# A change to a kernel

A Trainium2 kernel in raw Bass. Each change is traced through the code before it is run; then its result is given, and at the end why.

## The inputs

From the reference program:

~~~python
kernel_name = 'mk_vit_tower_d1_tok_img1024_r4_26cbeb'
~~~

The reference program's inputs, by name, type and shape:

~~~text
x: float32 [32, 3, 112, 112]
L0_tok_W: float32 [256, 768]
L0_tok_b: float32 [256]
L0_attn_w_attn: float32 [256, 768]
L0_attn_w_proj: float32 [256, 256]
L0_attn_lambda_q1: float32 [8]
L0_attn_lambda_q2: float32 [8]
L0_attn_lambda_k1: float32 [8]
L0_attn_lambda_k2: float32 [8]
L0_attn_gamma: float32 [16]
L0_ffn_Wg: float32 [16, 256]
L0_ffn_We_gate: float32 [16, 128, 256]
L0_ffn_We_up: float32 [16, 128, 256]
L0_ffn_We_down: float32 [16, 256, 128]
L0_ffn_Ws_gate: float32 [512, 256]
L0_ffn_Ws_up: float32 [512, 256]
L0_ffn_Ws_down: float32 [256, 512]
L0_ffn_Wsg: float32 [1, 256]
~~~

## The kernel

This version passes the check below. Parts that the changes do not touch are left out, as marked.

~~~python
from contextlib import ExitStack
import concourse.bass as bass
from concourse import mybir
F32 = mybir.dt.float32
F32R = mybir.dt.float32r
BF16 = mybir.dt.bfloat16
I32 = mybir.dt.int32
U32 = mybir.dt.uint32
ALU = mybir.AluOpType
ACT = mybir.ActivationFunctionType
AX = mybir.AxisListType
IMAGES, S, D, PIX = 32, 49, 256, 768
TOK = IMAGES * S
TT = 2 * S
NT = TOK // TT
WTP = 3
KP = PIX // 128
KD = D // 128
HP = 8
VW = 34
VN = 64
SLOT = 64
JT = SLOT + S
IC = JT + 1
NVX = 3
PARTS = 6
QPART = (0, 0, 1, 1, 0, 2)
KPART = (0, 1, 0, 1, 2, 0)
GI = 8
GRP = GI * S
NGRP = TOK // GRP
HALVES = 2 * IMAGES
NQK = 4 * NGRP
FIRST_QK = 6
E, TOPK, HID, SH_HID = 16, 2, 128, 512
BLK = 128
BX = 8
NBLK = (TOK * TOPK + E * (BLK - 1)) // BLK
ROW = D + 1
PADROW = 1 << 20
SH = 8 * S
NSH = TOK // SH
SB = SH_HID // 128
EGU = E * KD * 2 * HID
WE = EGU + E * D
SGU = SB * KD * 2 * HID
WSH = SGU + SB * D
STG = 1024
WSTG = 512
YG = 2
EPS = 1e-5
LAMBDA_INIT = 0.8 - 0.6
BIG = -1e30
C_ID = 0
C_UP = C_ID + 128
C_ONE = C_UP + 128
C_SEL = C_ONE + 128
C_MASK = C_SEL + 128
C_RESET = C_MASK + S
C_IOTA = C_RESET + E * NT
C_BLK = C_IOTA + E
C_TOK = C_BLK + NBLK
C_END = C_TOK + TOPK * NT
# ... lines 64 to 78 left out
def build(nc, xt, wt, tb, wa, wp, gam, lam, wg, we, wsh, cst, out):
    ctx = ExitStack()
    with ctx:
        V, A, T, G, SP = nc.vector, nc.scalar, nc.tensor, nc.gpsimd, nc.sync
        def sem(name):
            return ctx.enter_context(nc.semaphore(name))
        def bc(ap, shape):
            return ap.broadcast_to(shape)
        slots_x = nc.dram_tensor("slots_x", (NBLK * BLK, ROW), F32, kind="Internal").ap()
        picked = nc.dram_tensor("picked", (TOPK * TOK, D), F32, kind="Internal").ap()
# ... lines 89 to 91 left out
            def __init__(self, start, end):
                self.at, self.end = start, end
            def take(self, name, shape, dt=F32):
                size = 2 if dt == BF16 else 4
                for n in shape[1:]:
                    size *= n
                t = nc.alloc_sbuf_tensor_at(name, shape, dt, offset=self.at)
                self.at += (size + 31) // 32 * 32
                assert self.at <= self.end, (name, self.at - self.end)
                return t
# ... lines 102 to 132 left out
        ea = early.take
# ... lines 134 to 169 left out
        rs1 = [ea(f"rs1{n}", [TT, 1]) for n in range(2)]
        parts = ea("parts", [128, 4, 3, GRP], BF16)
        rest = ea("rest", [128, GRP])
        smax = [ea(f"smax{n}", [128, 8]) for n in range(2)]
        Sm = [ea(f"Sm{n}", [128, 4, 2, SLOT]) for n in range(2)]
        fc = Zone(early.at, ceiling)
        xr = [fc.take(f"xr{n}", [128, KP, TT]) for n in range(2)]
        x_h = [fc.take(f"x_h{n}", [128, KP, TT], F32R) for n in range(2)]
        PT = [ea(f"PT{n}", [JT, 4, IC]) for n in range(2)]
        on = ea("on", [128, 2, 8, 16])
        att = [ea(f"att{n}", [128, 2, HP, 16]) for n in range(2)]
        sq = ea("sq", [128, 2 * HP, 16])
        ao = ea("ao", [128, 2, HP, 16])
        aT_h = ea("aT_h", [128, 2, 2, S], F32R)
        aT_l = ea("aT_l", [128, 2, 2, S], F32R)
        assert fc.at <= early.at
        raw = [ea(f"raw{n}", [128, 2, 8, 17]) for n in range(2)]
        rz = [ea(f"rz{n}", [128, 2, 4, 2]) for n in range(2)]
        ms = ea("ms", [128, 2 * HP])
        ms2 = ea("ms2", [128, 2 * HP])
        rr = ea("rr", [128, 2 * HP])
        st2 = ea("st2", [TT, 6])
        mv2 = ea("mv2", [TT, 2])
        ve2 = ea("ve2", [TT, 1])
        rs2 = ea("rs2", [TT, 1])
        h2T = ea("h2T", [128, KD, TT])
        late = Zone(shared.at, ceiling)
        la = late.take
        we_h = la("we_h", [128, EGU], F32R)
        we_raw = Zone(late.at, ceiling).take("we_raw", [128, EGU])
        we_l = la("we_l", [128, EGU], F32R)
        sgl = la("sgl", [128, SH])
        hs = la("hs", [128, SH])
        hs_h = [la(f"hs_h{n}", [128, SB, SH], F32R) for n in range(2)]
        hs_l = [la(f"hs_l{n}", [128, SB, SH], F32R) for n in range(2)]
# ... lines 205 to 237 left out
        bank = [ctx.enter_context(nc.psum_tensor(f"bank{n}", [128, 512], F32)) for n in range(4)]
        pair = ctx.enter_context(nc.psum_tensor("pair", [128, 2, 512], F32))
        bank += [pair[:, n, :] for n in range(2)]
        bank += [ctx.enter_context(nc.psum_tensor(f"bank{n}", [128, 512], F32)) for n in (6, 7)]
# ... lines 242 to 248 left out
        pool_init = sem("pool_init")
# ... lines 250 to 255 left out
        hn_done, hn_turned, hT_hi, hT_lo = sem("hn_done"), sem("hn_turned"), sem("hT_hi"), sem("hT_lo")
        wa_hi, wa_lo, wp_g, wp_hi, wp_lo = sem("wa_hi"), sem("wa_lo"), sem("wp_g"), sem("wp_hi"), sem("wp_lo")
        lam_a, lam_b, lam_c, lam_d, lam_e = (sem(f"lam_{n}") for n in "abcde")
        v_made, v_kept = sem("v_made"), sem("v_kept")
        qk_made, part0, rest1, part1, part2 = (sem(n) for n in ("qk_made", "part0", "rest1", "part1", "part2"))
        q_stacked, k_stacked = ([sem(f"{m}_stacked{n}") for n in range(2)] for m in "qk")
        vx_made = sem("vx_made")
        scored, maxed, centred, turned, exped, weighed = (
            sem(n) for n in ("scored", "maxed", "centred", "turned", "exped", "weighed"))
        raw_kept, rz_done, on_done, att_done = (
            sem(n) for n in ("raw_kept", "rz_done", "on_done", "att_done"))
        sq_done, ms_done, ms2_done, rr_done = (sem(n) for n in ("sq_done", "ms_done", "ms2_done", "rr_done"))
        ao_done, ao_turned, aT_hi, aT_lo, projected = (
            sem(n) for n in ("ao_done", "ao_turned", "aT_hi", "aT_lo", "projected"))
        h2_done, st2_done, mv2_done, ve2_done, rs2_done = (
            sem(n) for n in ("h2_done", "st2_done", "mv2_done", "ve2_done", "rs2_done"))
        hn2_done, hn2_turned, h2T_done, h2T_hi, h2T_lo = (
            sem(n) for n in ("hn2_done", "hn2_turned", "h2T_done", "h2T_hi", "h2T_lo"))
        gated, logit_done = sem("gated"), sem("logit_done")
        topped = sem("topped")
# ... lines 276 to 291 left out
        def need(eng, s, value):
            if isinstance(value, int) and value <= 0:
                return
            eng.wait_ge(s, value)
        NG, NS = EGU // STG, WSH // WSTG
        DOWN_LAG = 5
        NU = NSH * SB
        assert NU == NT and NG * 2 == NU
        def pipeline(eng, steps, count, mod, lead, lag, peel, begin=None):
            def turn(b, q):
                if begin and q == 0:
                    begin(b)
                for ahead, step in steps:
                    if isinstance(b, int) and not 0 <= b + ahead < count:
                        continue
                    step(b + ahead, (q + ahead) % mod)
# ... lines 308 to 314 left out
        def blocks(eng, steps, begin=None):
            pipeline(eng, steps, NBLK, BX, 2, 2, BX, begin)
        def shared_expert(eng, gate_up, down, split=None):
            for u in range(NU + DOWN_LAG):
                if u < NU:
                    gate_up(u // SB, u % SB, u)
                    if split and u % 2 == 0:
                        split(u // 2)
                if u >= DOWN_LAG:
                    down(u - DOWN_LAG)
        QK_STEP = {7: 0, 8: 1, 9: 2, 10: 3, 13: 4, 14: 5}
        def tile_at(u, lag):
            t, r = divmod(u - lag, 4)
            return t if r == 0 and 0 <= t < NT else None
        def image_at(u, lag):
            i, r = divmod(u - lag, 2)
            return i if r == 0 and 0 <= i < IMAGES else None
        def product_at(u, lag):
            n, r = divmod(u - lag + 4 * FIRST_QK, 4)
            return n if r == 0 and FIRST_QK <= n < NQK else None
        LAST = 4 * (NT - 1) + 24
        def images_of(where):
            return where[:, 0:GI * (S + 1)].rearrange("p (a s) -> p a s", a=GI)[:, :, 0:S]
        def stacks(g):
            return 192 * (g // 2 + 1)
# ... lines 340 to 342 left out
            def load_x(i):
                need(sp, x_lo, i - 1)
                need(sp, x_hi, i - 1)
                sp.dma_start(xr[i % 2][:].rearrange("p k t -> p (k t)"), xt[i * 128:(i + 1) * 128, :]).then_inc(x_in[i % 2], 16)
# ... lines 347 to 391 left out
            def load_block(b):
                if b >= BX:
                    sp.wait_ge(b_turned, b - BX + 1)
                    sp.wait_ge(id_kept, b - BX + 1)
                sp.dma_start(bx[b % BX][:], slots_x[b * BLK:(b + 1) * BLK, :]).then_inc(bx_in[b % BX], 16)
# ... lines 397 to 409 left out
                    sp.dma_start(yt[g][:, k], picked[row0:row0 + YG * TT, :].rearrange("(t p) d -> p t d", t=YG)).then_inc(y_in[g], 16)
            for g in range(NT // YG):
                sp.wait_ge(fin_done, YG * (g + 1))
                sp.dma_start(out[g * YG * TT:(g + 1) * YG * TT, :].rearrange("(t p) d -> p t d", t=YG),
                             h[:, g * YG:(g + 1) * YG, :]).then_inc(fin_out, 16)
            sp.wait_ge(fin_out, 16 * NT // YG)
        @block.gpsimd
        def _(pool):
            G.memset(eps_1[:], EPS).then_inc(pool_init, 1)
            G.memset(half_neg[:], -0.5).then_inc(pool_init, 1)
            G.memset(eps_sq[:], 16.0 * EPS).then_inc(pool_init, 1)
            G.memset(pad[:, 0:D], 0.0).then_inc(pool_init, 1)
            G.memset(pad[:].bitcast(U32)[:, D:ROW], PADROW).then_inc(pool_init, 1)
            G.memset(woff[:], 0).then_inc(pool_init, 1)
            for n in range(2):
                G.memset(raw[n][:], 1.0).then_inc(pool_init, 1)
            for n in range(NVX):
                G.memset(vx[n][:], 0.0).then_inc(pool_init, 1)
            for n in range(2):
                G.memset(Sm[n][:, :, :, S:SLOT], BIG).then_inc(pool_init, 1)
            def split_lo(i):
                pool.wait_ge(x_hi, i + 1)
                need(pool, embedded, i - 1)
                G.tensor_tensor(x_l[i % 2][:], xr[i % 2][:], x_h[i % 2][:].bitcast(F32), ALU.subtract).then_inc(x_lo, 1)
            def h_inverse_root(i):
                b = i % 2
                pool.wait_ge(h_aggr, i + 1)
                need(pool, hn_done, i - 1)
                G.tensor_tensor(ve1[b][:], mv1[b][:, 1:2], eps_1[0:TT, :], ALU.add).then_inc(h_var, 1)
                pool.wait_ge(h_var, i + 1)
                G.tensor_tensor(rs1[b][:], ve1[b][:], half_neg[0:TT, 0:1], ALU.pow).then_inc(h_root, 1)
            def part_2(n):
                pool.wait_ge(part1, n + 1)
                G.tensor_tensor(parts[:, n % 4, 2, :], rest[:], parts[:, n % 4, 1, :], ALU.subtract).then_inc(part2, 1)
            def step(i):
                if i == 0:
                    split_lo(0)
                    split_lo(1)
                if i - 1 in QK_STEP:
                    part_2(QK_STEP[i - 1])
                if i + 2 < NT:
                    split_lo(i + 2)
                if i < NT:
                    h_inverse_root(i)
            def normalise(i):
                b = i % 2
                pool.wait_ge(rz_done, i + 1)
                need(pool, att_done, i)
                G.tensor_tensor(on[:].rearrange("p b m d -> p (b m) d"), raw[b][:].rearrange("p b m n -> p (b m) n")[:, :, 0:16],
                                bc(rz[b][:].rearrange("p b m j -> p (b m j)").unsqueeze(2), [128, 2 * HP, 16]), ALU.mult).then_inc(on_done, 1)
            def difference(i):
                pool.wait_ge(on_done, i + 1)
                o4 = on[:].rearrange("p b (m j) d -> p (b m) j d", j=2)
                need(pool, ao_done, i // 2 - 1)
                G.tensor_tensor(att[i // 2 % 2][:, i % 2], o4[:, :, 1, :], o4[:, :, 0, :], ALU.add).then_inc(att_done, 1)
            def att_of(t):
                return att[t % 2][:].rearrange("p i h d -> p (i h) d")
            def squares(t):
                pool.wait_ge(att_done, 2 * t + 2)
                need(pool, ms_done, t)
                G.tensor_tensor(sq[:], att_of(t), att_of(t), ALU.mult).then_inc(sq_done, 1)
            def head_norm(t):
                pool.wait_ge(ms_done, t + 1)
                G.tensor_tensor(ms2[:], ms[:], eps_sq[:], ALU.add).then_inc(ms2_done, 1)
                pool.wait_ge(ms2_done, t + 1)
                need(pool, ao_done, t)
                G.tensor_tensor(rr[:], ms2[:], half_neg[:], ALU.pow).then_inc(rr_done, 1)
                pool.wait_ge(rr_done, t + 1)
                need(pool, ao_turned, t)
                G.tensor_tensor(ao[:].rearrange("p i h d -> p (i h) d"), att_of(t),
                                bc(rr[:].unsqueeze(2), [128, 2 * HP, 16]), ALU.mult).then_inc(ao_done, 1)
            def h2_inverse_root(t):
                pool.wait_ge(mv2_done, t + 1)
                need(pool, hn2_done, t)
                G.tensor_tensor(ve2[:], mv2[:, 1:2], eps_1[0:TT, :], ALU.add).then_inc(ve2_done, 1)
                pool.wait_ge(ve2_done, t + 1)
                G.tensor_tensor(rs2[:], ve2[:], half_neg[0:TT, 0:1], ALU.pow).then_inc(rs2_done, 1)
            def h2_low(t):
                pool.wait_ge(h2T_hi, t + 1)
                tok = slice(t * TT, (t + 1) * TT)
                G.tensor_tensor(hn2T_l[:, :, tok], h2T[:], hn2T_h[:, :, tok].bitcast(F32), ALU.subtract).then_inc(h2T_lo, 1)
            padx = slots_x.rearrange("(n p r) d -> n p r d", p=128, r=5)
            def pad_rows(n):
                G.dma_start(padx[n:n + 1].rearrange("a p r d -> (a p) r d"), pad[:].unsqueeze(1).broadcast_to([128, 5, ROW])).then_inc(padded, 16)
            def slot(u):
                if (i := image_at(u, 4)) is not None:
                    normalise(i)
                    difference(i)
                if (t := tile_at(u, 7)) is not None:
                    squares(t)
                if (t := tile_at(u, 9)) is not None:
                    head_norm(t)
                if (t := tile_at(u, 14)) is not None:
                    h2_inverse_root(t)
                if (t := tile_at(u, 19)) is not None:
                    h2_low(t)
                if (n := product_at(u, 4)) is not None:
                    part_2(n)
                if u % 6 == 5 and u // 6 < NT // 2:
                    pad_rows(u // 6)
                if 54 <= u < 54 + 2 * NS and u % 2 == 0:
                    n = u // 2 - 27
                    pool.wait_ge(wsh_hi, n + 1)
                    cols = slice(n * WSTG, (n + 1) * WSTG)
                    G.tensor_tensor(wsh_l[:, cols], wsh_raw[:, cols], wsh_h[:, cols].bitcast(F32), ALU.subtract).then_inc(wsh_lo, 1)
# ... lines 515 to 533 left out
            def keep_id(b):
                q = b % BX
                pool.wait_ge(bx_in[q], 16 * (b // BX + 1))
                need(pool, by_out[q], 16 * (b // BX))
                G.tensor_copy(bid[q][:], bx[q][:].bitcast(U32)[:, D:ROW]).then_inc(id_kept, 1)
            ID_LEAD = 4
# ... lines 540 to 550 left out
        def _(act):
            A.preload_act_table_set("natural_log_exp_and_others")
            def split_x(i):
                act.wait_ge(x_in[i % 2], 16 * (i // 2) + 16)
                need(act, embedded, i - 1)
                A.activation(x_h[i % 2][:], xr[i % 2][:], ACT.Copy).then_inc(x_hi, 1)
            for n in range(WTP):
                k = slice(n * KP // WTP, (n + 1) * KP // WTP)
                if n == 0:
                    split_x(0)
                act.wait_ge(wt_in[n], 16)
                A.activation(wt_h[:, k], wraw[:].rearrange("p (k n) -> p k n", k=KP)[:, k], ACT.Copy).then_inc(wt_hi, 1)
            def keep_hT(i):
                act.wait_ge(hn_turned, i + 1)
                A.activation(hT_h[:, :, 2 * i:2 * i + 2, 0:S],
                             bank[4 + i % 2][:, 0:KD * TT].rearrange("p (k a s) -> p k a s", k=KD, a=2), ACT.Copy).then_inc(hT_hi, 1)
            def keep_v(i):
                act.wait_ge(v_made, i + 1)
                A.activation(vst[:, i, :], bank[2 + i % 2][:, 0:D], ACT.Copy).then_inc(v_kept, 1)
            def part_0(n, where):
                m, g = n % 4, n // 4
                act.wait_ge(qk_made, n + 1)
                if g:
                    act.wait_ge((q_stacked, k_stacked)[m // 2][(g - 1) % 2], stacks(g - 1))
                A.activation(parts[:, m, 0, :].rearrange("p (a s) -> p a s", a=GI), images_of(where), ACT.Copy, scale=0.125 if m < 2 else 1.0).then_inc(part0, 1)
            def part_1(n):
                act.wait_ge(rest1, n + 1)
                A.activation(parts[:, n % 4, 1, :], rest[:], ACT.Copy).then_inc(part1, 1)
            def vx_block(i):
                r = SLOT * (i % 2)
                act.wait_ge(pads_set, 2 * NVX)
                act.wait_ge(lam_e, 1)
                act.wait_ge(v_kept, i // 2 + 1)
                need(act, weighed, 2 * (i - NVX) + 2)
                for j in range(2):
                    A.activation(vx[i % NVX][SLOT * j:SLOT * j + S, j, 0:HP * VW].rearrange("p (h t n) -> p h t n", h=HP, t=2)[:, :, :, 0:16],
                                 vst[r:r + S, i // 2, :].rearrange("p (h t n) -> p h t n", h=HP, t=2), ACT.Copy,
                                 scale=neglam[r:r + S, 0:1] if j else 1.0).then_inc(vx_made, 1)
            def step(i):
                if 0 <= i - 3 < NT:
# ... lines 591 to 593 left out
                if i == 1:
                    act.wait_ge(wa_in, 16)
                    A.activation(wa_h[:], war[:], ACT.Copy).then_inc(wa_hi, 1)
                if i == 4:
                    act.wait_ge(lam_b, 1)
                    A.activation(laml[:], lam2[:], ACT.Exp).then_inc(lam_c, 1)
                    act.wait_ge(wp_g, 1)
                    A.activation(wp_h[:], wpg[:], ACT.Copy).then_inc(wp_hi, 1)
                if 0 <= i - 4 < NT:
                    keep_v(i - 4)
                if i - 1 in QK_STEP:
                    n = QK_STEP[i - 1]
                    part_0(n, bank[n % 2])
                    part_1(n)
            both_halves = pair[:].rearrange("p b (m n) -> p b m n", n=VN)
            def keep_weighed(i):
                b = i % 2
                act.wait_ge(weighed, 2 * i + 2)
                need(act, on_done, i - 1)
                act.wait_ge(pool_init, 13)
                for jj in range(2):
                    r = slice(SLOT * jj, SLOT if jj == 0 else JT)
                    A.activation(raw[b][r], both_halves[r, :, :, 17 * jj:17 * jj + 17], ACT.Copy).then_inc(raw_kept, 1)
            def exp_half(u):
                b = u % 2
                act.wait_ge(turned, u + 1)
                need(act, weighed, u - 1)
                A.activation(PT[b][:].rearrange("p a t -> p (a t)"), bank[2 + b][0:JT, 0:4 * IC], ACT.Exp).then_inc(exped, 1)
            def slot(u):
                if (i := image_at(u, 4)) is not None:
                    keep_weighed(i)
                if (t := tile_at(u, 20)) is not None:
                    act.wait_ge(gated, t + 1)
                    A.activation(logits[:, t, :], bank[7][0:TT, 0:E + 1], ACT.Copy).then_inc(logit_done, 1)
                if (n := product_at(u, 3)) is not None:
                    part_1(n)
                if (i := image_at(u, -1)) is not None:
                    vx_block(i)
                if 0 <= u - 1 < HALVES:
                    exp_half(u - 1)
                if (n := product_at(u, 1)) is not None:
                    part_0(n, bank[6])
                if (t := tile_at(u, 18)) is not None:
                    act.wait_ge(hn2_turned, t + 1)
                    need(act, h2T_lo, t)
                    need(act, gated, t)
                    A.activation(h2T[:].rearrange("p k t -> p (k t)"), bank[7][:, 0:KD * TT], ACT.Copy).then_inc(h2T_done, 1)
                    act.wait_ge(h2T_done, t + 1)
                    A.activation(hn2T_h[:, :, t * TT:(t + 1) * TT], h2T[:], ACT.Copy).then_inc(h2T_hi, 1)
                if (t := tile_at(u, 11)) is not None:
                    act.wait_ge(ao_turned, t + 1)
                    need(act, projected, t)
                    A.activation(aT_h[:], bank[6][:, 0:256].rearrange("p (i j t) -> p j i t", i=2, j=2)[:, :, :, 0:S],
                                 ACT.Copy).then_inc(aT_hi, 1)
                if 53 <= u < 53 + 2 * NS and u % 2 == 1:
                    n = u // 2 - 26
                    if n == 0:
                        act.wait_ge(wsh_in, 16)
                    A.activation(wsh_h[:, n * WSTG:(n + 1) * WSTG], wsh_raw[:, n * WSTG:(n + 1) * WSTG], ACT.Copy).then_inc(wsh_hi, 1)
            for i in range(NT + 1):
                step(i)
# ... lines 655 to 663 left out
            def split_expert(n):
                act.wait_ge(we_in[n // 2], 16)
                A.activation(we_h[:, n * STG:(n + 1) * STG], we_raw[:, n * STG:(n + 1) * STG], ACT.Copy).then_inc(w_hi, 1)
            def shared_gate_up(c, b, u):
                act.wait_ge(sh_g, u + 1)
                need(act, sh_h, u)
                A.activation(sgl[:], bank[(2 * b) % 4][:, 0:SH], ACT.Silu).then_inc(sh_silu, 1)
                act.wait_ge(sh_h, u + 1)
                need(act, sh_y, 4 * (c - 1))
                A.activation(hs_h[c % 2][:, b, :], hs[:], ACT.Copy).then_inc(sh_hi, 1)
            shared_expert(act, shared_gate_up, lambda t: None, split_expert)
            def block_hi(b, q):
                act.wait_ge(b_turned, b + 1)
                need(act, b_gu, b - 3)
                A.activation(bxT_h[q % 4][:].rearrange("p k t -> p (k t)"), bank[q % 2][:, 0:D], ACT.Copy).then_inc(b_hi, 1)
            def block_silu(b, q):
                par = q % 2
                act.wait_ge(b_gu, b + 1)
                need(act, b_h, b - 1)
                A.activation(bsg[par][:], bank[2 + par][:, 0:HID], ACT.Silu).then_inc(b_silu, 1)
            def block_hT(b, q):
                par = q % 2
                act.wait_ge(b_hturned, b + 1)
                need(act, b_y, b - 1)
                A.activation(bhT[par][:], bank[4 + par][:, 0:BLK], ACT.Copy).then_inc(b_hT, 1)
            blocks(act, [(2, block_hi), (0, block_silu), (-1, block_hT)])
        @block.vector
        def _(dve):
            def h_of(i):
                return h[:, i:i + 1, :].rearrange("p a n -> p (a n)")
            for t_ in (hT_h, hT_l):
                V.memset(t_[:].bitcast(F32).rearrange("p k a s -> p (k a) s")[:, :, S:SLOT], 0.0).then_inc(init_done, 1)
            dve.wait_ge(pool_init, 13)
            for n in range(NVX):
                for j in range(2):
                    v = vx[n][SLOT * j:SLOT * j + S, j, 0:HP * VW].rearrange("p (h t n) -> p h t n", h=HP, t=2)
                    V.memset(v[:, :, :, 16], 1.0).then_inc(pads_set, 1)
            for n in range(WTP):
                k = slice(n * KP // WTP, (n + 1) * KP // WTP)
                dve.wait_ge(wt_hi, n + 1)
                V.tensor_tensor(wt_l[:, k], wraw[:].rearrange("p (k n) -> p k n", k=KP)[:, k],
                                wt_h[:, k].bitcast(F32), ALU.subtract).then_inc(wt_lo, 1)
            def setup(i):
                if i == 1:
                    dve.wait_ge(small_in, 64)
                    V.tensor_tensor(lamt[:], lam_sb[:, 0:2, :], lam_sb[:, 2:4, :], ALU.mult).then_inc(lam_a, 1)
                    dve.wait_ge(lam_a, 1)
                    V.tensor_reduce(lam2[:], lamt[:], AX.X, ALU.add).then_inc(lam_b, 1)
# ... lines 712 to 714 left out
                if i == 3:
                    dve.wait_ge(wp_in, 16)
                    V.tensor_scalar(wpg[:], wpr[:], gam_sb[:], 4.0 * (1.0 - LAMBDA_INIT), ALU.mult, ALU.mult).then_inc(wp_g, 1)
                if i == 5:
                    dve.wait_ge(lam_c, 1)
# ... lines 720 to 724 left out
                if i == 6:
                    dve.wait_ge(cst_in, 16)
                    V.tensor_copy(sel_bf[:], cs[:, C_SEL:C_SEL + 128]).then_inc(init_done, 1)
                    V.tensor_copy(mask_bf[:], bc(cs[:, C_MASK:C_MASK + S].unsqueeze(1), [128, 8, S])).then_inc(init_done, 1)
                if i == 7:
                    V.tensor_copy(one_bf[:], cs[:, C_ONE:C_ONE + 128]).then_inc(init_done, 1)
# ... lines 731 to 734 left out
            def embed_out(i):
                b = i % 2
                dve.wait_ge(small_in, 64)
                dve.wait_ge(embedded, i + 1)
                V.tensor_tensor(h_of(i), bank[6 + b][0:TT, 0:D], bias[:], ALU.add).then_inc(h_done, 1)
                dve.wait_ge(h_done, i + 1)
                V.bn_stats(st1[b][:], h_of(i)).then_inc(h_stats, 1)
                dve.wait_ge(h_stats, i + 1)
                V.bn_aggr(mv1[b][:], st1[b][:]).then_inc(h_aggr, 1)
            def norm(i):
                b = i % 2
                dve.wait_ge(h_root, i + 1)
                need(dve, hn_turned, i - 1)
                V.tensor_scalar(hn[b][:], h_of(i), mv1[b][:, 0:1], rs1[b][:], ALU.subtract, ALU.mult).then_inc(hn_done, 1)
            def keep_lo(i):
                dve.wait_ge(hT_hi, i + 1)
                two = slice(2 * i, 2 * i + 2)
                V.tensor_tensor(hT_l[:, :, two, 0:S], bank[4 + i % 2][:, 0:KD * TT].rearrange("p (k a s) -> p k a s", k=KD, a=2),
                                hT_h[:, :, two, 0:S].bitcast(F32), ALU.subtract).then_inc(hT_lo, 1)
            def qk_rest(n, where):
                dve.wait_ge(part0, n + 1)
                need(dve, part2, n)
                V.scalar_tensor_tensor(rest[:].rearrange("p (a s) -> p a s", a=GI), images_of(where), 0.125 if n % 4 < 2 else 1.0,
                                       parts[:, n % 4, 0, :].rearrange("p (a s) -> p a s", a=GI),
                                       ALU.mult, ALU.subtract).then_inc(rest1, 1)
            def step(i):
                if 0 <= i - 3 < NT:
                    keep_lo(i - 3)
                if 0 <= i - 1 < NT:
                    norm(i - 1)
                if i - 1 in QK_STEP:
                    n = QK_STEP[i - 1]
                    qk_rest(n, bank[n % 2])
                if i < NT:
                    embed_out(i)
                setup(i)
            def score_of(u):
                return bank[u % 2][:, 0:8 * S].rearrange("p (m s) -> p m s", m=8)
            def row_max(u):
                dve.wait_ge(scored, u + 1)
                V.tensor_reduce(smax[u % 2][:], score_of(u), AX.X, ALU.max).then_inc(maxed, 1)
            def centre(u):
                b = u % 2
                dve.wait_ge(maxed, u + 1)
                need(dve, turned, u - 1)
                dve.wait_ge(pool_init, 13)
                V.tensor_tensor(Sm[b][:].rearrange("p m j s -> p (m j) s")[:, :, 0:S], score_of(u),
                                bc(smax[b][:].unsqueeze(2), [128, 8, S]), ALU.subtract).then_inc(centred, 1)
            def top2(i):
                dve.wait_ge(logit_done, i + 1)
                V.max(mx8[:, i, :], logits[:, i, 0:E]).then_inc(topped, 1)
                dve.wait_ge(topped, 2 * i + 1)
                V.max_index(ix8[:, i, :], mx8[:, i, :], logits[:, i, 0:E]).then_inc(topped, 1)
            def slot(u):
                if u < HALVES:
                    row_max(u)
                if (t := tile_at(u, 12)) is not None:
                    dve.wait_ge(aT_hi, t + 1)
                    need(dve, projected, t)
                    V.tensor_tensor(aT_l[:], bank[6][:, 0:256].rearrange("p (i j t) -> p j i t", i=2, j=2)[:, :, :, 0:S],
                                    aT_h[:].bitcast(F32), ALU.subtract).then_inc(aT_lo, 1)
                if (t := tile_at(u, 13)) is not None:
                    dve.wait_ge(projected, t + 1)
                    V.tensor_tensor(h_of(t), bank[7][0:TT, 0:D], h_of(t), ALU.add).then_inc(h2_done, 1)
                if (n := product_at(u, 2)) is not None:
                    qk_rest(n, bank[6])
                if (t := tile_at(u, 15)) is not None:
                    dve.wait_ge(rs2_done, t + 1)
                    V.tensor_scalar(hn2x[:, t, 0:D], h_of(t), mv2[:, 0:1], rs2[:], ALU.subtract, ALU.mult).then_inc(hn2_done, 1)
                if u < HALVES:
                    centre(u)
                if (t := tile_at(u, 13)) is not None:
                    dve.wait_ge(h2_done, t + 1)
                    V.bn_stats(st2[:], h_of(t)).then_inc(st2_done, 1)
                    dve.wait_ge(st2_done, t + 1)
                    V.bn_aggr(mv2[:], st2[:]).then_inc(mv2_done, 1)
                if (i := image_at(u, 4)) is not None:
                    dve.wait_ge(raw_kept, 2 * i + 2)
                    need(dve, on_done, i - 1)
                    V.reciprocal(rz[i % 2][:].rearrange("p b m j -> p b (m j)"), raw[i % 2][:, :, :, 16]).then_inc(rz_done, 1)
                if (t := tile_at(u, 8)) is not None:
                    dve.wait_ge(sq_done, t + 1)
                    need(dve, ms2_done, t)
                    V.tensor_reduce(ms[:], sq[:], AX.X, ALU.add).then_inc(ms_done, 1)
                if (t := tile_at(u, 23)) is not None:
                    top2(t)
            for i in range(NT + 1):
                step(i)
            slot(0)
# ... lines 824 to 829 left out
            def link(ins):
                done[0] += 1
                ins.then_inc(routing, 1)
                dve.wait_ge(routing, done[0])
# ... lines 834 to 841 left out
            link(V.reciprocal(w1[:], ed1[:]))
            V.tensor_tensor(w2[:], w1[:], ed[:], ALU.mult).then_inc(weights_known, 1)
            link(V.tensor_scalar(ez1[:], ez[:], 1.0, None, ALU.add))
            V.reciprocal(sig[:], ez1[:]).then_inc(weights_known, 1)
            dve.wait_ge(counted, 1)
            tot = bank[7][0:TT, 0:E * NT]
# ... lines 848 to 864 left out
            nq = NBLK // BX
            V.tensor_scalar(woff[:, 0:nq, 0:BX], eid[:], float(KD * 2 * HID), None, ALU.mult).then_inc(eids_known, 1)
            V.tensor_scalar(woff[:, 1:nq + 1, BX:BX + 2], eid[:, :, BX - 2:BX], float(D), None, ALU.mult).then_inc(eids_known, 1)
            V.tensor_scalar(woff[:, 0:nq, BX + 2:2 * BX], eid[:, :, 0:BX - 2], float(D), None, ALU.mult).then_inc(eids_known, 1)
            def split_expert(n):
                dve.wait_ge(w_hi, n + 1)
                V.tensor_tensor(we_l[:, n * STG:(n + 1) * STG], we_raw[:, n * STG:(n + 1) * STG], we_h[:, n * STG:(n + 1) * STG].bitcast(F32),
                                ALU.subtract).then_inc(w_lo, 1)
            dve.wait_ge(weights_known, 2)
            dve.wait_ge(padded, 16 * NT // 2)
            def shared_gate_up(c, b, u):
                dve.wait_ge(sh_silu, u + 1)
                dve.wait_ge(sh_u, u + 1)
                need(dve, sh_hi, u)
                need(dve, sh_lo, u)
                V.tensor_tensor(hs[:], sgl[:], bank[(2 * b + 1) % 4][:, 0:SH], ALU.mult).then_inc(sh_h, 1)
                dve.wait_ge(sh_hi, u + 1)
                need(dve, sh_y, 4 * (c - 1))
                V.tensor_tensor(hs_l[c % 2][:, b, :], hs[:], hs_h[c % 2][:, b, :].bitcast(F32), ALU.subtract).then_inc(sh_lo, 1)
            def shared_down(t):
                dve.wait_ge(sh_y, t + 1)
                V.scalar_tensor_tensor(h_of(t), bank[4 + t % 2][0:TT, 0:D], sig[:, t:t + 1], h_of(t),
                                       ALU.mult, ALU.add).then_inc(sh_acc, 1)
            shared_expert(dve, shared_gate_up, shared_down, split_expert)
            def block_lo(b, q):
                dve.wait_ge(b_hi, b + 1)
                V.tensor_tensor(bxT_l[q % 4][:].rearrange("p k t -> p (k t)"), bank[q % 2][:, 0:D],
                                bxT_h[q % 4][:].rearrange("p k t -> p (k t)").bitcast(F32), ALU.subtract).then_inc(b_lo, 1)
            def block_h(b, q):
                par = q % 2
                dve.wait_ge(b_silu, b + 1)
                need(dve, b_hturned, b - 1)
                V.tensor_tensor(bh[par][:], bsg[par][:], bank[2 + par][:, HID:2 * HID], ALU.mult).then_inc(b_h, 1)
            def block_keep(b, q):
                dve.wait_ge(b_y, b + 1)
                need(dve, by_out[q], 2 * b - 2 * q)
                V.tensor_copy(by[q][:], bank[6 + q % 2][:, 0:D]).then_inc(b_ykept, 1)
            blocks(dve, [(2, block_lo), (0, block_h), (-2, block_keep)])
            dve.wait_ge(sh_acc, NT)
            for t in range(NT):
                g, q = t // YG, t % YG
                dve.wait_ge(y_in[g], 32)
                V.scalar_tensor_tensor(h_of(t), yt[g][:, 0, q, :], w1[:, t:t + 1], h_of(t), ALU.mult, ALU.add).then_inc(part_sum, 1)
                dve.wait_ge(part_sum, t + 1)
                V.scalar_tensor_tensor(h_of(t), yt[g][:, 1, q, :], w2[:, t:t + 1], h_of(t), ALU.mult, ALU.add).then_inc(fin_done, 1)
        @block.tensor
        def _(pe):
            def product(out, pairs):
                n = 3 * len(pairs)
                for m, (lh, ll, rh, rl) in enumerate(pairs):
                    for q, (a, b) in enumerate(((lh, rh), (lh, rl), (ll, rh))):
                        last = T.matmul(out, a, b, start=(3 * m + q == 0), stop=(3 * m + q == n - 1))
                return last
            def embed(i):
                b = i % 2
                pe.wait_ge(x_lo, i + 1)
                need(pe, h_done, i - 1)
                for k in range(KP):
                    if i == 0 and k % (KP // WTP) == 0:
                        pe.wait_ge(wt_lo, k // (KP // WTP) + 1)
                    xh, xl, wh, wl = x_h[b][:, k, :], x_l[b][:, k, :], wt_h[:, k, :], wt_l[:, k, :]
                    for q, (lhs, rhs) in enumerate(((xh, wh), (xh, wl), (xl, wh))):
                        last = T.matmul(bank[6 + b][0:TT, 0:D], lhs, rhs, start=(k == 0 and q == 0), stop=(k == KP - 1 and q == 2))
                last.then_inc(embedded, 1)
            def turn_hn(i):
                b = i % 2
                pe.wait_ge(cst_in, 16)
                pe.wait_ge(hn_done, i + 1)
                need(pe, hT_lo, i - 1)
                for k in range(KD):
                    last = T.transpose(bank[4 + b][:, k * TT:(k + 1) * TT], hn[b][:, k * 128:(k + 1) * 128], ident[0:TT, 0:TT])
                last.then_inc(hn_turned, 1)
            def values(i):
                def tokens(t, k):
                    return t[:, k, 2 * i:2 * i + 2, :].rearrange("p a s -> p (a s)")
                pe.wait_ge(wa_lo, 1)
                pe.wait_ge(init_done, 2)
                pe.wait_ge(hT_lo, i + 1)
                need(pe, v_kept, i - 1)
                product(bank[2 + i % 2][:, 0:D], [(tokens(hT_h, k), tokens(hT_l, k), wa_h[:, k, 2 * D:], wa_l[:, k, 2 * D:])
                                                  for k in range(KD)]).then_inc(v_made, 1)
            def qk(n, where):
                g, m = divmod(n, 4)
                tok = slice(g * GI, (g + 1) * GI)
                w = slice(m * 128, (m + 1) * 128)
                pe.wait_ge(wa_lo, 1)
                pe.wait_ge(hT_lo, min(4 * (g + 1), NT))
                need(pe, rest1, n - 1)
                product(where[:, 0:GI * (S + 1)], [(wa_h[:, k, w], wa_l[:, k, w], hT_h[:, k, tok, 0:S + 1], hT_l[:, k, tok, 0:S + 1])
                                          for k in range(KD)]).then_inc(qk_made, 1)
            def step(i):
                if i < NT:
                    embed(i)
                if 0 <= i - 2 < NT:
                    turn_hn(i - 2)
                if 0 <= i - 3 < NT:
                    values(i - 3)
                if i in QK_STEP:
                    qk(QK_STEP[i], bank[QK_STEP[i] % 2])
# ... lines 964 to 978 left out
            def turn(u):
                b = u % 2
                pe.wait_ge(centred, u + 1)
                pe.wait_ge(v_kept, NT)
                need(pe, exped, u - 1)
                for m in range(4):
                    last = T.transpose(bank[2 + b][0:JT, m * IC:(m + 1) * IC], Sm[b][0:IC, m].rearrange("p j s -> p (j s)")[:, 0:JT], ident[0:IC, 0:IC])
                last.then_inc(turned, 1)
            def weigh(u):
                b, i = u % 2, u // 2
                pe.wait_ge(exped, u + 1)
                pe.wait_ge(vx_made, 2 * i + 2)
                need(pe, raw_kept, 2 * i)
                for m in range(4):
                    h0 = (4 * b + m) * VW
                    last = T.matmul(bank[4 + b][0:JT, m * 2 * VN:(m + 1) * 2 * VN].rearrange("p (j n) -> p j n", j=2), PT[b][:, m, 0:JT],
                                    vx[i % NVX][:, :, h0:h0 + VN], start=True, stop=True)
                last.then_inc(weighed, 1)
            def slot(u):
                if u < HALVES:
                    scores(u)
                if 0 <= u - 1 < HALVES:
                    turn(u - 1)
                if (n := product_at(u, 1)) is not None:
                    pe.wait_ge(h_done, NT)
                    need(pe, aT_lo, (u - 9) // 4)
                    qk(n, bank[6])
                if (t := tile_at(u, 18)) is not None:
                    pe.wait_ge(hn2_done, t + 1)
                    pe.wait_ge(h2_done, min((u - 10) // 4, NT))
                    need(pe, logit_done, t)
                    for k in range(KD):
                        end = T.transpose(bank[7][:, k * TT:(k + 1) * TT], hn2x[:, t, k * 128:(k + 1) * 128], ident[0:TT, 0:TT])
                    end.then_inc(hn2_turned, 1)
                if (t := tile_at(u, 11)) is not None:
                    pe.wait_ge(ao_done, t + 1)
                    pe.wait_ge(rest1, min((u + 25) // 4, NQK))
                    need(pe, aT_lo, t)
                    for i in range(2):
                        end = T.transpose(bank[6][:, i * 128:(i + 1) * 128], ao[:, i, :, :].rearrange("p h d -> p (h d)"), ident)
                    end.then_inc(ao_turned, 1)
                if (t := tile_at(u, 19)) is not None:
                    pe.wait_ge(h2T_done, t + 1)
                    for k in range(KD):
                        end = T.matmul(bank[7][0:TT, 0:E + 1], h2T[:, k, :], wg_sb[:, k, :], start=(k == 0), stop=(k == KD - 1))
                    end.then_inc(gated, 1)
                if 0 <= u - 2 < HALVES:
                    weigh(u - 2)
                if (t := tile_at(u, 12)) is not None:
                    pe.wait_ge(wp_lo, 1)
                    pe.wait_ge(aT_lo, t + 1)
                    need(pe, logit_done, min((u - 16) // 4, NT))
                    product(bank[7][0:TT, 0:D], [(aT_h[:, j].rearrange("p i t -> p (i t)"), aT_l[:, j].rearrange("p i t -> p (i t)"), wp_h[:, j, :], wp_l[:, j, :])
                                                 for j in range(2)]).then_inc(projected, 1)
                if u in SHARED_AT:
                    shared_product(*SHARED_AT[u])
            SHARED_AT = {66: (0, 0), 67: (0, 1), 69: (1, 0), 70: (1, 1)}
# ... lines 1036 to 1060 left out
            def shared_gate_up(c, b, u):
                if u >= 2:
                    shared_product(u, 0)
                    shared_product(u, 1)
            def shared_down(t):
                c, tt = divmod(t, SB)
                rows = slice(tt * TT, (tt + 1) * TT)
                pe.wait_ge(sh_lo, SB * c + SB)
                need(pe, sh_acc, t - 1)
                product(bank[4 + t % 2][0:TT, 0:D], [(hs_h[c % 2][:, b, rows], hs_l[c % 2][:, b, rows],
                                                      wsh_h[:, SGU + b * D:SGU + (b + 1) * D], wsh_l[:, SGU + b * D:SGU + (b + 1) * D])
                                                     for b in range(SB)]).then_inc(sh_y, 1)
# ... lines 1073 to 1079 left out
            def block_turn(b, q):
                par = q % 2
                pe.wait_ge(bx_in[q], 2 * b + 16 - 2 * q)
                need(pe, b_lo, b - 1)
                for k in range(KD):
                    last = T.transpose(bank[par][:, k * BLK:(k + 1) * BLK], bx[q][:, k * 128:(k + 1) * 128], ident)
                last.then_inc(b_turned, 1)
            offsets = [T.alloc_register(f"offset{n}") for n in range(2 * BX)]
            at = [None] * (2 * BX)
            def expert_weights(b):
                T.load(offsets, woff[:].rearrange("p a n -> p (a n)")[0:1, bass.ds(2 * b, 2 * BX)])
                for n in range(2 * BX):
                    low, high = (0, (E - 1) * KD * 2 * HID) if n < BX else (0, (E - 1) * D)
                    at[n] = T.snap(offsets[n], min_val=low, max_val=high)
            def block_gu(b, q):
                par = q % 2
                e = at[q]
                pe.wait_ge(b_lo, b + 1)
                need(pe, b_h, b - 1)
                product(bank[2 + par][:, 0:2 * HID], [(bxT_h[q % 4][:, k, :], bxT_l[q % 4][:, k, :],
                                                       we_h[:, bass.ds(e + k * 2 * HID, 2 * HID)],
                                                       we_l[:, bass.ds(e + k * 2 * HID, 2 * HID)])
                                                      for k in range(KD)]).then_inc(b_gu, 1)
            def block_hturn(b, q):
                par = q % 2
                pe.wait_ge(b_h, b + 1)
                need(pe, b_hT, b - 1)
                if isinstance(b, int) and b < 2:
                    pe.wait_ge(sh_acc, NT - 1 + b)
                T.transpose(bank[4 + par][:, 0:BLK], bh[par][:], ident).then_inc(b_hturned, 1)
            def block_down(b, q):
                par = q % 2
                e = at[BX + (q + 2) % BX]
                pe.wait_ge(b_hT, b + 1)
                need(pe, b_ykept, b - 1)
                T.matmul(bank[6 + par][:, 0:D], bhT[par][:], we_d[:, bass.ds(e, D)], start=True, stop=True).then_inc(b_y, 1)
            blocks(pe, [(2, block_turn), (0, block_gu), (-1, block_hturn), (-2, block_down)], begin=expert_weights)
def kernel(**inputs):
# ... lines 1118 to 1122 left out
    P_, G_ = 16, 7
# ... lines 1124 to 1129 left out
    def gate_up(w):
        return w.reshape(w.shape[0], 2 * HID, KD, 128).transpose(3, 0, 2, 1).reshape(128, -1)
    arrays = {
# ... lines 1133 to 1137 left out
        "gam": np.tile(a["L0_attn_gamma"], HP).reshape(128, 1),
# ... lines 1139 to 1146 left out
    aps = [nc.dram_tensor(k, v.shape, mb.dt.from_np(v.dtype), kind="ExternalInput").ap() for k, v in arrays.items()]
    aps.append(nc.dram_tensor("out", (TOK, D), F32, kind="ExternalOutput").ap())
# ... lines 1149 to 1152 left out
~~~

## The check

Each version is built for the chip and then run in the instruction-level simulator with its race detector on. The run must end, and the outputs must be finite and agree with the reference within bounds. A version can fail by a data race, a semaphore race, a deadlock, NaN or inf, wrong values, a read of memory that it has not written, or a refusal by the build. The simulator fills memory that was never written with NaN and refuses most reads of bytes that still belong to an earlier tile. The race detector takes semaphore waits and drains, with what follows from them, as order. Queue order serves between TensorE's matmuls and transposes, except in the row-tile case below; on another engine it does not order a compute instruction's write after an earlier compute instruction's read, whatever the distance. It also counts as data races, when nothing orders them, two engines on one PSUM bank and 32-partition quadrant, reads included; two matmuls from different row tiles of one tiling mode into one bank and quadrant; and two Pool instructions in which different Q7 cores both read or both write the same 16 partitions, the cores being counted from each operand's start partition. A wait on an engine's compute instruction covers its earlier compute instructions. Most reads of SBUF or PSUM bytes last written under another tensor's name are refused, padding included.

## Change 1, to the kernel above

~~~diff
--- before.py
+++ after.py
@@ -176,14 +176,14 @@
         xr = [fc.take(f"xr{n}", [128, KP, TT]) for n in range(2)]
         x_h = [fc.take(f"x_h{n}", [128, KP, TT], F32R) for n in range(2)]
         PT = [ea(f"PT{n}", [JT, 4, IC]) for n in range(2)]
-        on = ea("on", [128, 2, 8, 16])
         att = [ea(f"att{n}", [128, 2, HP, 16]) for n in range(2)]
         sq = ea("sq", [128, 2 * HP, 16])
         ao = ea("ao", [128, 2, HP, 16])
         aT_h = ea("aT_h", [128, 2, 2, S], F32R)
         aT_l = ea("aT_l", [128, 2, 2, S], F32R)
+        h2T = ea("h2T", [128, KD, TT])
         assert fc.at <= early.at
-        raw = [ea(f"raw{n}", [128, 2, 8, 17]) for n in range(2)]
+        on = ea("on", [128, 2, 8, 16])
         rz = [ea(f"rz{n}", [128, 2, 4, 2]) for n in range(2)]
         ms = ea("ms", [128, 2 * HP])
         ms2 = ea("ms2", [128, 2 * HP])
@@ -192,7 +192,6 @@
         mv2 = ea("mv2", [TT, 2])
         ve2 = ea("ve2", [TT, 1])
         rs2 = ea("rs2", [TT, 1])
-        h2T = ea("h2T", [128, KD, TT])
         late = Zone(shared.at, ceiling)
         la = late.take
         we_h = la("we_h", [128, EGU], F32R)
@@ -262,8 +261,7 @@
         vx_made = sem("vx_made")
         scored, maxed, centred, turned, exped, weighed = (
             sem(n) for n in ("scored", "maxed", "centred", "turned", "exped", "weighed"))
-        raw_kept, rz_done, on_done, att_done = (
-            sem(n) for n in ("raw_kept", "rz_done", "on_done", "att_done"))
+        rz_done, on_done, att_done = (sem(n) for n in ("rz_done", "on_done", "att_done"))
         sq_done, ms_done, ms2_done, rr_done = (sem(n) for n in ("sq_done", "ms_done", "ms2_done", "rr_done"))
         ao_done, ao_turned, aT_hi, aT_lo, projected = (
             sem(n) for n in ("ao_done", "ao_turned", "aT_hi", "aT_lo", "projected"))
@@ -416,13 +414,12 @@
         @block.gpsimd
         def _(pool):
             G.memset(eps_1[:], EPS).then_inc(pool_init, 1)
+            G.memset(on[:], 0.0).then_inc(pool_init, 1)
             G.memset(half_neg[:], -0.5).then_inc(pool_init, 1)
             G.memset(eps_sq[:], 16.0 * EPS).then_inc(pool_init, 1)
             G.memset(pad[:, 0:D], 0.0).then_inc(pool_init, 1)
             G.memset(pad[:].bitcast(U32)[:, D:ROW], PADROW).then_inc(pool_init, 1)
             G.memset(woff[:], 0).then_inc(pool_init, 1)
-            for n in range(2):
-                G.memset(raw[n][:], 1.0).then_inc(pool_init, 1)
             for n in range(NVX):
                 G.memset(vx[n][:], 0.0).then_inc(pool_init, 1)
             for n in range(2):
@@ -451,14 +448,8 @@
                     split_lo(i + 2)
                 if i < NT:
                     h_inverse_root(i)
-            def normalise(i):
-                b = i % 2
-                pool.wait_ge(rz_done, i + 1)
-                need(pool, att_done, i)
-                G.tensor_tensor(on[:].rearrange("p b m d -> p (b m) d"), raw[b][:].rearrange("p b m n -> p (b m) n")[:, :, 0:16],
-                                bc(rz[b][:].rearrange("p b m j -> p (b m j)").unsqueeze(2), [128, 2 * HP, 16]), ALU.mult).then_inc(on_done, 1)
             def difference(i):
-                pool.wait_ge(on_done, i + 1)
+                pool.wait_ge(on_done, 2 * i + 2)
                 o4 = on[:].rearrange("p b (m j) d -> p (b m) j d", j=2)
                 need(pool, ao_done, i // 2 - 1)
                 G.tensor_tensor(att[i // 2 % 2][:, i % 2], o4[:, :, 1, :], o4[:, :, 0, :], ALU.add).then_inc(att_done, 1)
@@ -493,7 +484,6 @@
                 G.dma_start(padx[n:n + 1].rearrange("a p r d -> (a p) r d"), pad[:].unsqueeze(1).broadcast_to([128, 5, ROW])).then_inc(padded, 16)
             def slot(u):
                 if (i := image_at(u, 4)) is not None:
-                    normalise(i)
                     difference(i)
                 if (t := tile_at(u, 7)) is not None:
                     squares(t)
@@ -605,23 +595,12 @@
                     n = QK_STEP[i - 1]
                     part_0(n, bank[n % 2])
                     part_1(n)
-            both_halves = pair[:].rearrange("p b (m n) -> p b m n", n=VN)
-            def keep_weighed(i):
-                b = i % 2
-                act.wait_ge(weighed, 2 * i + 2)
-                need(act, on_done, i - 1)
-                act.wait_ge(pool_init, 13)
-                for jj in range(2):
-                    r = slice(SLOT * jj, SLOT if jj == 0 else JT)
-                    A.activation(raw[b][r], both_halves[r, :, :, 17 * jj:17 * jj + 17], ACT.Copy).then_inc(raw_kept, 1)
             def exp_half(u):
                 b = u % 2
                 act.wait_ge(turned, u + 1)
                 need(act, weighed, u - 1)
                 A.activation(PT[b][:].rearrange("p a t -> p (a t)"), bank[2 + b][0:JT, 0:4 * IC], ACT.Exp).then_inc(exped, 1)
             def slot(u):
-                if (i := image_at(u, 4)) is not None:
-                    keep_weighed(i)
                 if (t := tile_at(u, 20)) is not None:
                     act.wait_ge(gated, t + 1)
                     A.activation(logits[:, t, :], bank[7][0:TT, 0:E + 1], ACT.Copy).then_inc(logit_done, 1)
@@ -693,7 +672,7 @@
                 return h[:, i:i + 1, :].rearrange("p a n -> p (a n)")
             for t_ in (hT_h, hT_l):
                 V.memset(t_[:].bitcast(F32).rearrange("p k a s -> p (k a) s")[:, :, S:SLOT], 0.0).then_inc(init_done, 1)
-            dve.wait_ge(pool_init, 13)
+            dve.wait_ge(pool_init, 12)
             for n in range(NVX):
                 for j in range(2):
                     v = vx[n][SLOT * j:SLOT * j + S, j, 0:HP * VW].rearrange("p (h t n) -> p h t n", h=HP, t=2)
@@ -777,9 +756,21 @@
                 b = u % 2
                 dve.wait_ge(maxed, u + 1)
                 need(dve, turned, u - 1)
-                dve.wait_ge(pool_init, 13)
+                dve.wait_ge(pool_init, 12)
                 V.tensor_tensor(Sm[b][:].rearrange("p m j s -> p (m j) s")[:, :, 0:S], score_of(u),
                                 bc(smax[b][:].unsqueeze(2), [128, 8, S]), ALU.subtract).then_inc(centred, 1)
+            both_halves = pair[:].rearrange("p b (m n) -> p b m n", n=VN)
+            def normalise(i):
+                z = rz[i % 2][:].rearrange("p b m j -> p b (m j)")
+                dve.wait_ge(weighed, 2 * i + 2)
+                V.reciprocal(z[0:JT], both_halves[0:JT, :, :, 16]).then_inc(rz_done, 1)
+                dve.wait_ge(rz_done, i + 1)
+                need(dve, att_done, i)
+                dve.wait_ge(pool_init, 12)
+                for jj in range(2):
+                    r = slice(SLOT * jj, SLOT if jj == 0 else JT)
+                    V.tensor_tensor(on[r], both_halves[r, :, :, 17 * jj:17 * jj + 16],
+                                    bc(z[r].unsqueeze(3), [r.stop - r.start, 2, 8, 16]), ALU.mult).then_inc(on_done, 1)
             def top2(i):
                 dve.wait_ge(logit_done, i + 1)
                 V.max(mx8[:, i, :], logits[:, i, 0:E]).then_inc(topped, 1)
@@ -809,9 +800,7 @@
                     dve.wait_ge(st2_done, t + 1)
                     V.bn_aggr(mv2[:], st2[:]).then_inc(mv2_done, 1)
                 if (i := image_at(u, 4)) is not None:
-                    dve.wait_ge(raw_kept, 2 * i + 2)
-                    need(dve, on_done, i - 1)
-                    V.reciprocal(rz[i % 2][:].rearrange("p b m j -> p b (m j)"), raw[i % 2][:, :, :, 16]).then_inc(rz_done, 1)
+                    normalise(i)
                 if (t := tile_at(u, 8)) is not None:
                     dve.wait_ge(sq_done, t + 1)
                     need(dve, ms2_done, t)
@@ -988,7 +977,7 @@
                 b, i = u % 2, u // 2
                 pe.wait_ge(exped, u + 1)
                 pe.wait_ge(vx_made, 2 * i + 2)
-                need(pe, raw_kept, 2 * i)
+                need(pe, on_done, 2 * i)
                 for m in range(4):
                     h0 = (4 * b + m) * VW
                     last = T.matmul(bank[4 + b][0:JT, m * 2 * VN:(m + 1) * 2 * VN].rearrange("p (j n) -> p j n", j=2), PT[b][:, m, 0:JT],
~~~

### Trace

1. The hunks in order:
   - SBUF layout: `on` leaves the region overlaid by `xr`/`x_h`, `h2T` enters it, and `raw0/1` go.
   - Semaphores: `raw_kept` goes.
   - Pool start: a memset of `on` is added and two of `raw` are dropped.
   - Pool: `normalise` goes, and `difference` waits `on_done` at `2 * i + 2`.
   - ACT: `keep_weighed` goes.
   - DVE: the `pool_init` waits become 12, and a new `normalise` reads `pair` (banks 4, 5) and writes `rz` and `on`.
   - PE: `weigh` waits `on_done` at `2 * i`.

2. Layout, since the overlay is guarded by `assert fc.at <= early.at`. One `xr` is 6·98·4 = 2352 bytes, rounded to 2368, so the four tensors take 9472.
   - The early side from PT is: PT 2·1824 = 3648, att 2·1024 = 2048, sq 1024, ao 1024, aT_h and aT_l 2·800 = 1600, giving 9344.
   - `h2T` adds 800, giving 10144, and 9472 ≤ 10144 holds.
   - `on` starts at 10144, clear of the overlay, so its early memset cannot collide with image loads.
   - The early zone shrinks by 2·1088 = 2176 bytes, so it cannot run out here.

3. Does `h2T`, at 9344 to 10144, clash with `x_h1` (7104 to 9456)? ACT writes `h2T` first at slot 18, after `act.wait_ge(hn2_turned, t + 1)`. That increment comes from PE, which runs it after all of its `embed` calls. PE's `pe.wait_ge(x_lo, i + 1)` also brings in Pool's reads of `x_h`. The write covers 128 partitions by 196 elements, exactly what is read later, so no byte keeps the old name. The shifted `att`, `sq`, `ao` and `aT` are first written behind `weighed` or `ao_turned`, also after the embeds.

4. The `late` zone overlays the early zone as well. The loads into `we_raw` are in left-out lines, so whether their waits fit the moved tensors cannot be read. The last uses of `on` and `h2T` come at slot 66 (image 31) and slot 79 (tile 15), no later than before the change.

5. `pool_init` count: eps_1, on, half_neg, eps_sq, pad, pad and woff are 7, vx 3, Sm 2, total 12. Both printed DVE waits outside `normalise`, and the one inside it, ask for 12. ACT's wait for 13 went with `keep_weighed`. Its writes to `vx` are behind `act.wait_ge(pads_set, 2 * NVX)`, which DVE issues after its own `pool_init` wait. `pad_rows(0)` at Pool slot 5 follows `h_aggr` waits, which carry the same order. No printed wait asks for a value beyond the total.

6. Shapes in the new `normalise`. `pair` is [128, 2, 512], viewed with n = 64 as [128, 2, 8, 64].
   - The reciprocal reads [113, 2, 8] into `z[0:JT]`, which is [113, 2, 8].
   - The multiplies use `r` = 0:64 and 64:113. `in0` is [64 or 49, 2, 8, 16], `z[r].unsqueeze(3)` broadcasts to the same shape, and `on[r]` matches.
   - Three free dims are already used by the `aT_l` subtraction on this engine.
   - There is one PSUM input and one SBUF input, both starting at partition 0 or 64. The Trainium skill's PSUM page allows VectorE one PSUM tensor input, and the output is in SBUF.

7. Is column 16 the right denominator for rows 64:113? The old code took their value from column 17 + 16 = 33. In `weigh`, `out[p, j, n]` sums `PT[:, m, p]` against `vx[:, j, h0 + n]`. `V.memset(v[:, :, :, 16], 1.0)` fills both t = 0 and t = 1 for each head and each j. Columns 16 and 33 thus hold the same sum of the same weights for any given row and j. ACT scales only columns 0:16 with `neglam`. Values still come from `17 * jj:17 * jj + 16`, so the result is the earlier one.

8. Rows 113:128. Previously `raw` = 1.0 gave ones there; now `on` keeps its memset 0.0. `difference` gives 0, `squares` 0, `ms` 0, and `ms2` = 16·EPS > 0, so `pow` stays finite and `ao` is 0. After the transpose, columns 113:128 are dropped by `[:, :, :, 0:S]` on a j slot of 64. `rz` rows 113:128 are no longer read. Rows 49:63 are computed as before from written PSUM.

9. Hazards on `rz`. For i = 0 the wait is `weighed` ≥ 2, then the reciprocal, then `rz_done` ≥ 1 before the multiplies read it. For i = 2 `rz0` is rewritten, and queue order does not protect the multiplies of i = 0. `weighed` ≥ 6 needs weigh(4), which waited `on_done` ≥ 4, meaning both multiplies of images 0 and 1. At i = 31, `weighed` ≥ 64 implies `on_done` ≥ 62. The write after read is ordered through PE.

10. Hazards on `on`, which is single-buffered. `need(dve, att_done, i)` makes image i wait for difference(i − 1), the reader of the old contents. Pool reads after `on_done` ≥ 2i + 2, both halves. Its own memset is ordered to that read through `pool_init` 12 and DVE. The increments of `on_done` come from one engine, two per image, and cannot be met by another source.

11. Banks 4 and 5. DVE reads both after `weighed` ≥ 2i + 2. weigh(2i + 2) and weigh(2i + 3) wait `on_done` ≥ 2i + 2, and a wait on the second multiply covers the reciprocal and the first multiply. ACT no longer touches `pair` here. PE's next printed user is `shared_down`, which waits `sh_lo`, a later DVE increment. No two engines meet on a bank and quadrant in the printed lines.

12. Can the longer PE to DVE loop lock? PE slot 18 reaches weigh(16) and waits `on_done` ≥ 16, from normalise(7) in DVE slot 18.
    - Before it, DVE needs scored(18), which PE issues at the top of slot 18; turned ≥ 17 from slot 17; and part0 from ACT slot 17.
    - `weighed` ≥ 16 comes from PE slot 17.
    - `att_done` ≥ 7 comes from Pool slot 16, whose `difference(6)` needs `on_done` 14 and `ao_done` ≥ 2 from head_norm(1) at Pool slot 13.
    - ACT slot 17 needs exp_half(16) (turned 17, weighed 15) and vx_block(9) (weighed 14), all earlier.

    The first trip waits for nothing on `on_done` (value 0). Last trip: weigh(62) in slot 64 waits for 62 from DVE slot 64. Each edge points backwards.

13. ACT lost its `weighed` and `on_done` waits. Does anything lean on them? `exp_half` keeps `need(act, weighed, u - 1)` before reusing PT, `vx_block` keeps its own `weighed` need, and `aT_h` keeps `projected`. Each printed ACT writer has its own guard.

14. Weighing: no printed line yields a fault. The riskiest new access is DVE's direct read of `pair` against PE's next weigh, closed by `need(pe, on_done, 2 * i)`; the second is column 16 for the upper rows, closed by the ones memset over both t. What remains is the unseen load waits of the late zone over moved tensors. The forecast is a pass.

Verdict before the run: it passes the check (chance of passing: 87 in 100).

### Result

The version passed the check. It also gave the right result on a Trainium2 chip.

## Why change 1 passed

A near version read memory that it had not written, or went out of bounds:

~~~text
RuntimeError: Attempt to read data for sbuf tensor on_127 (id: 84) accessed memory that's potentially conflicting with
  - xr1_122 (line 98, 
~~~

From that version to this one:

~~~diff
--- before.py
+++ after.py
@@ -177,5 +177,4 @@
         x_h = [fc.take(f"x_h{n}", [128, KP, TT], F32R) for n in range(2)]
         PT = [ea(f"PT{n}", [JT, 4, IC]) for n in range(2)]
-        on = ea("on", [128, 2, 8, 16])
         att = [ea(f"att{n}", [128, 2, HP, 16]) for n in range(2)]
         sq = ea("sq", [128, 2 * HP, 16])
@@ -183,5 +182,7 @@
         aT_h = ea("aT_h", [128, 2, 2, S], F32R)
         aT_l = ea("aT_l", [128, 2, 2, S], F32R)
+        h2T = ea("h2T", [128, KD, TT])
         assert fc.at <= early.at
+        on = ea("on", [128, 2, 8, 16])
         rz = [ea(f"rz{n}", [128, 2, 4, 2]) for n in range(2)]
         ms = ea("ms", [128, 2 * HP])
@@ -192,5 +193,4 @@
         ve2 = ea("ve2", [TT, 1])
         rs2 = ea("rs2", [TT, 1])
-        h2T = ea("h2T", [128, KD, TT])
         late = Zone(shared.at, ceiling)
         la = late.take
@@ -415,4 +415,5 @@
         def _(pool):
             G.memset(eps_1[:], EPS).then_inc(pool_init, 1)
+            G.memset(on[:], 0.0).then_inc(pool_init, 1)
             G.memset(half_neg[:], -0.5).then_inc(pool_init, 1)
             G.memset(eps_sq[:], 16.0 * EPS).then_inc(pool_init, 1)
@@ -672,5 +673,5 @@
             for t_ in (hT_h, hT_l):
                 V.memset(t_[:].bitcast(F32).rearrange("p k a s -> p (k a) s")[:, :, S:SLOT], 0.0).then_inc(init_done, 1)
-            dve.wait_ge(pool_init, 11)
+            dve.wait_ge(pool_init, 12)
             for n in range(NVX):
                 for j in range(2):
@@ -756,5 +757,5 @@
                 dve.wait_ge(maxed, u + 1)
                 need(dve, turned, u - 1)
-                dve.wait_ge(pool_init, 11)
+                dve.wait_ge(pool_init, 12)
                 V.tensor_tensor(Sm[b][:].rearrange("p m j s -> p (m j) s")[:, :, 0:S], score_of(u),
                                 bc(smax[b][:].unsqueeze(2), [128, 8, S]), ALU.subtract).then_inc(centred, 1)
@@ -766,4 +767,5 @@
                 dve.wait_ge(rz_done, i + 1)
                 need(dve, att_done, i)
+                dve.wait_ge(pool_init, 12)
                 for jj in range(2):
                     r = slice(SLOT * jj, SLOT if jj == 0 else JT)
~~~

The new `normalise` writes only `on[0:64]` and `on[64:113]`, while `difference` and the later Pool instructions take all 128 partitions. Rows 113 to 127 of `on` therefore need another writer. `G.memset(on[:], 0.0)` is that writer, and `dve.wait_ge(pool_init, 12)` in `normalise` orders it before the first multiply, and so before the `on_done` that Pool awaits.

The memset comes at the start, so it holds only if no image load shares the bytes. In the near version `on` followed PT, at bytes 3648 to 4672 of the overlaid region. `xr1` takes 2368 to 4720, so it covers `on` completely. No memset stood there, and rows 113 to 127 still belonged to `xr1`. The message names exactly `on` and `xr1`. The reading instruction is not printed; it is likely the add in `difference`.

In the passing version `on` is taken after the assert, at 10144, above the overlay's end at 9472. Without `on`, the tensors before the assert would total only 9344 bytes; `h2T` lifts that to 10144, so `assert fc.at <= early.at` holds.

The rule comes from the check's text: most reads of bytes last written under another tensor's name are refused. The kept zeros stay harmless, since `16.0 * EPS` keeps `pow` finite and `0:S` drops those columns.

The trace in hindsight. The forecast was right. Steps 2 and 8 decided it: step 2 puts `on` at 10144, clear of the overlay, and step 8 finds that rows 113:128 hold the memset's zeros and are dropped after the transpose. Step 10 orders the memset before the read. Step 8 has one slip: "Rows 49:63 are computed as before" should be 49:64, as row 63 also lies in the first multiply. Step 14 ranks the `pair` read and column 16 highest, while the near run shows the uncovered rows of `on` to be the place that broke. Step 4 rested on left-out loads into the late zone; the simulator pass settles that doubt for the check. The chip result was right as well.

To carry over. When a full-partition intermediate is replaced by partial-partition writes of the tensor that is read whole, find who writes the remaining rows under that name, and check that an early memset of them does not share bytes with an overlaid tensor loaded later.
